# A change to a kernel

A Trainium2 kernel in raw Bass. Each change is traced through the code before it is run; then its result is given, and at the end why.

## The inputs

From the reference program:

~~~python
kernel_name = 'mk_adaln_d1_jaxref_r4_555c22'
~~~

The reference program's inputs, by name, type and shape:

~~~text
L0_attn_x: float32 [4, 512, 512]
L0_attn_Wq: float32 [512, 2048]
L0_attn_bq: float32 [2048]
L0_attn_Wk: float32 [512, 2048]
L0_attn_bk: float32 [2048]
L0_attn_Wv: float32 [512, 2048]
L0_attn_bv: float32 [2048]
L0_attn_Wo: float32 [2048, 512]
L0_attn_bo: float32 [512]
L0_ffn_gate_weight: float32 [8, 512]
L0_ffn_w_gate: float32 [8, 352, 512]
L0_ffn_w_up: float32 [8, 352, 512]
L0_ffn_w_down: float32 [8, 512, 352]
L0_ffn_sw_gate: float32 [704, 512]
L0_ffn_sw_up: float32 [704, 512]
L0_ffn_sw_down: float32 [512, 704]
L0_c: float32 [4, 512]
L0_wmod: float32 [512, 3072]
~~~

## The kernel

This version passes the check below. Parts that the changes do not touch are left out, as marked.

~~~python
from contextlib import ExitStack
import numpy as np
import concourse.bass as bass
from concourse import mybir
F32 = mybir.dt.float32
F32R = mybir.dt.float32r
I32 = mybir.dt.int32
U32 = mybir.dt.uint32
ALU = mybir.AluOpType
ACT = mybir.ActivationFunctionType
AX_X = mybir.AxisListType.X
P = 128
D = 512
DC = D // P
B = 4
T = 512
TT = T // P
NT = B * TT
N = B * T
H = 16
HP = H // 2
HD = H * P
NIT = HP * B
TRI = TT * (TT + 1) // 2 * P
E = 8
F = 352
FC = 3
FK = [P, P, F - 2 * P]
NX = E + 2
WG, WU, WD = 0, DC * F, 2 * DC * F
WE = 2 * DC * F + FC * D
NCH = 4 * NIT
CH = NX * WE // NCH
NSLOT = 2 * NT + E - 1
NB1 = 6
NB2 = NT - NB1
R0 = NT + NB1
Z0 = R0 + NSLOT
NJ = Z0 + NB2
NOH = 40
WGA = F + E
WUA = DC * WGA
# ... lines 43 to 48 left out
EPS = 1e-5
assert CH * NCH == NX * WE and NSLOT % 2 == 1 and R0 % 2 == 0 and NB1 % 2 == 0 and F == sum(FK)
# ... lines 51 to 57 stand in the diff
PT_AT = [0, T, 2 * T]
PT_BANKS = [4, 5, 0]
# ... lines 60 to 78 left out
def half_banks(v):
    return [6, 7, 0, 1, 2, 3, 6] if v == 0 else [BANK_SEQ[(7 * (v - 1) + k) % 8] for k in range(7)]
# ... lines 81 to 86 stand in the diff
    half(0)
    plain(2)
    plain(3)
    for v in range(1, NV):
        half(v)
# ... lines 92 to 111 left out
def adaln_layer(nc, x, wq, bq, wk, bk, wv, bv, wo, bo, gate_t, wexp, c_t, wmod, ident_in, causal_in,
                tri_in, coef_in, out):
    ctx = ExitStack()
    with ctx:
# ... lines 116 to 125 left out
        wx_hi_d = dram("experts_hi", (P, NX * WE))
        wx_lo_d = dram("experts_lo", (P, NX * WE))
        rows_d = dram("ffn_rows", (N, D))
        y_d = dram("slot_results", (NSLOT * P, D))
        bank = [ctx.enter_context(nc.psum_tensor(f"bank{i}", [P, T], F32)) for i in range(8)]
# ... lines 131 to 153 left out
        raw = [chunks(k * DC * 2 * P, "c n", c=DC, n=2 * P) for k in range(2)]
# ... lines 155 to 183 left out
        ring = [k_ring[:, e] for e in range(3)]
        mod_row = {0: q_out[0:B, 2, :], 1: q_out[0:B, 3, :], 3: ct[0][0:B, :], 2: mod_a, 4: mod_a, 5: mod_a}
        xs = [x_in] + [x_later[:, b] for b in range(B - 1)]
        def t_part(j, k, which):
            if j == 1:
                return (h_hi, h_lo)[which][:, (2 * k + 1) * DC:(2 * k + 1) * DC + 2, :]
            at = 6 * which + {3: 0, 4: 2, 2: 4}[j]
# ... lines 191 to 198 left out
        wv_raw = sbuf(s2, "wv_raw", [P, DC, 2 * P])
        q_raw = sbuf(s2, "q_raw", [P, H, 64])
        wv_hi = sbuf(s2, "wv_hi", [P, DC, 2 * P], F32R)
        wv_lo = sbuf(s2, "wv_lo", [P, DC, 2 * P], F32R)
# ... lines 203 to 206 left out
        wo_raw = sbuf(s2, "wo_raw", [P, 2, D])
# ... lines 208 to 219 left out
        wo_hi = sbuf(s2, "wo_hi", [P, 2, D], F32R)
        wo_lo = sbuf(s2, "wo_lo", [P, 2, D], F32R)
        ch_raw = sbuf(s2, "ch_raw", [P, 2, CH])
        ch_hi = sbuf(s2, "ch_hi", [P, 2, CH], F32R)
        ch_lo = sbuf(s2, "ch_lo", [P, 2, CH], F32R)
# ... lines 225 to 233 left out
        h2 = sbuf(s3, "h2", [P, TT, D])
        xin = sbuf(s3, "xin", [P, 2, D])
# ... lines 236 to 238 left out
        g_raw = sbuf(s3, "g_raw", [P, DC, E])
# ... lines 240 to 260 left out
        over = sbuf(s3, "over", [P, E, NT])
# ... lines 262 to 274 left out
        g_hi, g_lo = (w[:, 0:WUA].rearrange("p (c n) -> p c n", c=DC)[:, :, F:WGA] for w in (w_hi, w_lo))
# ... lines 276 to 278 left out
        const_ld = sem("const_ld")
# ... lines 280 to 322 left out
        wv_ld = sem("wv_ld")
        wo_ld = sem("wo_ld")
        k_ld = [sem("k_ld_even"), sem("k_ld_odd")]
        wv_ok = sem("wv_ok")
        wv_hi_ok = sem("wv_hi_ok")
        wo_ok = sem("wo_ok")
        acc_ok = sem("acc_ok")
        q_ld = sem("q_ld")
        q_ok = sem("q_split")
        v_full = sem("v_full")
        v_hi_ok = sem("v_hi_ok")
        v_ok = sem("v_ok")
        s_full = sem("s_full")
# ... lines 336 to 338 left out
        s_exp = sem("s_exp")
# ... lines 340 to 343 left out
        pt_ok = sem("pt_ok")
# ... lines 345 to 348 left out
        wo_add = sem("wo_add")
        ch_ld = [sem("ch_ld0"), sem("ch_ld1")]
        ch_ok = sem("ch_ok")
        ch_st = [sem("ch_st0"), sem("ch_st1")]
        bo_ld = sem("bo_ld")
        mods_ld = [sem(f"mods_ld{b}") for b in range(B)]
        we_ld = [sem(f"shared_ld{k}") for k in range(3)]
# ... lines 356 to 363 left out
        g_hi_ok = sem("g_hi_ok")
        h2_ok = sem("h2_ok")
        h2_st = sem("h2_st")
        g_ok = sem("g_ok")
# ... lines 368 to 370 left out
        xin_ld = [sem("xin_ld0"), sem("xin_ld1")]
        xg_ld = [sem("x_gathered0"), sem("x_gathered1")]
        xt_full = sem("xt_full")
# ... lines 374 to 407 left out
        def wait_apart(eng, *waits):
            waits = [(s, v if isinstance(v, int) else eng.to_reg(v)) for s, v in waits]
            eng.wait_ge(c_ld, 16)
            for s, v in waits:
                eng.wait_ge(s, v)
# ... lines 413 to 416 left out
        def walk_steps(eng, step):
            step(0, 0, True, False)
            with eng.Fori(0, HP - 1) as p:
                for b in range(1, B):
                    step(p, b, False, False)
                step(p + 1, 0, False, False)
            for b in range(1, B):
                step(HP - 1, b, False, b == B - 1)
# ... lines 425 to 431 left out
        rows_t = rows_d.rearrange("(t p) d -> p t d", p=P)
# ... lines 433 to 444 left out
        def _(sp):
# ... lines 446 to 492 left out
            def half(v):
# ... lines 494 to 513 left out
                else:
                    kv = K_NO[v]
                    for k, (done, count, b, h) in enumerate(((k22_ok, kv + 1, b1, 1), (kl_ok, 3 * kv + 1, b0, 0),
                                                             (kl_ok, 3 * kv + 2, b1, 0), (kl_ok, 3 * kv + 3, b0, 1))):
                        e = (4 * kv + k) % 3
                        sp.wait_ge(done, count)
# ... lines 520 to 522 left out
                if v == NV - 3:
                    sp.wait_ge(w_full, 7 * (NV - 2))
                    sp.dma_start(wv_raw[:, :, :], wv_v[:, :, 0:2 * P]).then_inc(wv_ld, 16)
# ... lines 526 to 535 left out
            def load_q(p, b):
                sp.dma_start(q_raw[:, :, :], q_v[:, b, :, bass.ds(p * 64, 64)]).then_inc(q_ld, 16)
            def load_k(n, s):
                sp.dma_start(k_both[s][:, :, :, :].bitcast(F32).rearrange("p k h t -> p (k h t)").unsqueeze(1),
                             k_v[:, bass.ds(n, 1), :]).then_inc(k_ld[s], 16)
# ... lines 541 to 545 left out
            sp.dma_start(wo_raw[:, :, :], wo_v[:, 0:2, :]).then_inc(wo_ld, 16)
            for s in range(2):
                sp.dma_start(ch_raw[:, s, :], wexp[:, s * CH:(s + 1) * CH]).then_inc(ch_ld[s], 16)
            def load_mods(b):
                sp.wait_ge(v_full, (NIT - B + b) * 2 + 2)
                sp.dma_start(mods[:, b, :, :].rearrange("p k d -> p (k d)"),
                             mod_d[b:b + 1, 2 * D:6 * D].to_broadcast([P, 4 * D])).then_inc(mods_ld[b], 16)
            def load_xr(b):
# ... lines 554 to 562 stand in the diff
                    if k == 0:
                        sp.dma_start(w[:, 0:WUA].bitcast(F32).rearrange("p (c n) -> p c n", c=DC)[:, :, 0:F],
                                     wx_d[:, src].rearrange("p (c n) -> p c n", c=DC)).then_inc(we_ld[k], 16)
                    else:
                        to = slice(at + DC * E, end + DC * E)
                        sp.dma_start(w[:, to].bitcast(F32), wx_d[:, src]).then_inc(we_ld[k], 16)
            def step(p, b, first, last):
                n = p * B + b
                tail = b - 1 if isinstance(p, int) and p == HP - 1 else -1
                if tail == 2:
                    sp.wait_ge(wv_ok, HP)
                    sp.wait_ge(q_ok, NIT * 2)
# ... lines 575 to 617 stand in the diff
            walk_steps(sp, step)
            load_mods(3)
            load_xr(3)
            def load_w(e, s):
                sp.dma_start(w_hi[:, s * W1:s * W1 + WE].bitcast(F32), wx_hi_d[:, e * WE:(e + 1) * WE]).then_inc(w_ld[s], 16)
# ... lines 623 to 630 stand in the diff
            sp.wait_ge(y_full, NT)
            load_w(0, 0)
            sp.wait_ge(tab_ok, 1)
            def routed(r, k):
                n = r + R0
                nxt = sp.value_load(tab[0:1, 3, bass.ds(r, 1)], min_val=1, max_val=E + 1)
# ... lines 637 to 646 left out
            def store_y(r, s):
                sp.wait_ge(y_ev, r + 1)
                sp.dma_start(y_t[:, bass.ds(r, 1), :], y_sb[:, s, :].unsqueeze(1)).then_inc(y_st[s], 16)
# ... lines 650 to 661 left out
        def _(pool):
# ... lines 663 to 667 left out
            def sums(i):
# ... lines 669 to 673 left out
                pool.tensor_tensor(s_raw[:, 2], w11, w21, ALU.subtract).then_inc(sum_ok, 1)
                pool.wait_ge(sum_ok, k + 1)
                pool.tensor_tensor(s_raw[:, 1], s_raw[:, 0], w11, ALU.subtract).then_inc(sum_ok, 1)
                pool.wait_ge(sum_ok, k + 3)
                pool.tensor_tensor(s_raw[:, 3], w12, s_raw[:, 1], ALU.subtract).then_inc(sum_ok, 1)
# ... lines 679 to 686 left out
            q_nat_hi = q_hi[:, :, :].rearrange("p h (r j) -> p h r j", j=H)
            q_nat_lo = q_lo[:, :, :].rearrange("p h (r j) -> p h r j", j=H)
            q_in = q_raw[:, :, :].rearrange("p j (h r) -> p h r j", h=2)
            def run(what, base):
                for k, (raw, hi, lo, waits, done) in enumerate(what):
                    wait_apart(pool, *waits)
                    pool.tensor_copy(hi, raw).then_inc(split_hi, 1)
                    pool.wait_ge(split_hi, base + (k + 1))
                    pool.tensor_tensor(lo, raw, hi.bitcast(F32), ALU.subtract).then_inc(done, 1)
            def half(v):
                if v in SUMS:
                    sums(SUMS[v])
                if v in K_NO:
                    if v == NV - 1:
                        pool.wait_ge(w_full, 7 * NV)
                        run([(q_in[:, 0], q_nat_hi[:, 0], q_nat_lo[:, 0], [(q_ld, 16)], q_ok),
                             (q_in[:, 1], q_nat_hi[:, 1], q_nat_lo[:, 1], [], q_ok)], 0)
                    for k, src in ((1, e1_s), (2, ct[0]), (3, ct[1])):
                        n = 4 * K_NO[v] + k
                        e = n % 3
# ... lines 707 to 716 stand in the diff
                pool.wait_ge(k_st[e], 16 * len([k for k in range(4 * NK) if k % 3 == e]))
            def c_pre(b):
                def scaled(t):
                    a = acc[:, b * TT + t, :]
                    pool.wait_ge(wo_add, (NIT - B + b) * TT + t + 1)
                    pool.tensor_tensor(a, a, mods[:, b, 0, :], ALU.mult).then_inc(x1_scaled, 1)
                pool.wait_ge(mods_ld[b], 16)
                scaled(0)
                for t in range(TT):
                    if t + 1 < TT:
                        scaled(t + 1)
                    a = acc[:, b * TT + t, :]
                    pool.wait_ge(x1_scaled, b * TT + t + 1)
                    pool.wait_ge(xr_ld, b * 16 + 16)
                    ins = pool.tensor_tensor(a, a, xr[:, t, :], ALU.add)
                ins.then_inc(x1_ok, 1)
            def c_seed_of(b):
                pool.wait_ge(c_var, b + 1)
                pool.tensor_tensor(rs0[:, :], ve[:, :], mh[:, :], ALU.pow).then_inc(c_seed, 1)
                pool.wait_ge(c_seed, b * C_SEED + 1)
                pool.tensor_tensor(nt1[:, :], rs0[:, :], rs0[:, :], ALU.mult).then_inc(c_seed, 1)
                pool.wait_ge(c_seed, b * C_SEED + 2)
                pool.tensor_tensor(nt2[:, :], nt1[:, :], ve[:, :], ALU.mult).then_inc(c_seed, 1)
                pool.wait_ge(c_seed, b * C_SEED + 3)
                pool.tensor_scalar(nt1[:, :], nt2[:, :], -0.5, 1.5, ALU.mult, ALU.add).then_inc(c_seed, 1)
                pool.wait_ge(c_seed, b * C_SEED + 4)
# ... lines 743 to 785 stand in the diff
            def add_y(t, n, s):
                wait_apart(pool, (y_gb, n + 1))
                pool.tensor_tensor(acc[:, bass.ds(t, 1), :], acc[:, bass.ds(t, 1), :], y_sb[:, s, :].unsqueeze(1),
                                   ALU.add).then_inc(y_add, 1)
            def quad0(b, hidden, first):
# ... lines 791 to 804 left out
            add_shared(NT - 1)
            add_shared(NT)
# ... lines 807 to 813 stand in the diff
                pool.indirect_dma_start(
                    out=xin[:, n % 2, :], out_offset=None, in_=rows_d,
                    in_offset=bass.IndirectOffsetOnAxis(ap=ids[:, r:r + 1], axis=0),
                    bounds_check=N - 1, oob_is_err=True).then_inc(xg_ld[n % 2], 16)
            gather_x(0)
            for n in range(NT + 3, R0 - 2):
# ... lines 820 to 848 left out
        def _(act):
# ... lines 850 to 885 left out
            def batch(b):
# ... lines 887 to 922 left out
            def half(v):
                i, s = HALVES[v]
                kind, pair = UNITS[i]
                if v:
                    act.wait_ge(half_ok, sum_count(v - 1, C11))
                    if v - 1 in K_NO:
                        act.wait_ge(kl_ok, 3 * K_NO[v - 1] + 1)
                else:
                    act.wait_ge(wq0_ok, 1)
                act.wait_ge(w_full, 7 * v + 1)
                act.activation(e1_s, bank[half_banks(v)[0]][:, :], ACT.Copy).then_inc(e1_ok, 1)
                if v in PREPARE:
                    unit_high(PREPARE[v])
                if v == 0:
                    batch(2)
                if v == NV - 3:
                    act.wait_ge(bo_ld, 16)
                    act.wait_ge(ul_ok, 2 * NU)
                    bias_rows(0)
                if v == NV - 2:
                    act.wait_ge(mod_full, 6)
                    bias_rows(3)
                if kind == "k":
                    for k, (done, src) in enumerate(((C22, g_s), (C11, e1_s), (C12, ct[0]), (C21, ct[1]))):
                        n = 4 * K_NO[v] + k
                        if n == 4 * NK - 1:
                            act.activation(ln_rs0[:, 0, 0:1], ident[:, 0:1], ACT.Exp)
                        if n >= 3:
                            act.wait_ge(k_st[n % 3], 16 * (n // 3))
                        elif n == 0:
                            act.wait_ge(t_ok, 8)
                        act.wait_ge(half_ok, sum_count(v, done))
                        act.activation(ring[n % 3][:, 0, :], src, ACT.Copy).then_inc(kh_ok, 1)
            stage1_order(plain, half)
            stage1_over(act)
            def step(p, b, first, last):
                n = p * B + b
                def exps(i, m):
# ... lines 961 to 964 left out
                    for r in rows:
                        at = ROW_AT[r] - ROW_AT[rows[0]]
# ... lines 967 to 970 left out
                    ins.then_inc(s_exp, 1)
# ... lines 972 to 978 left out
                def v_part(g):
                    if g == 0 and not first:
                        act.wait_ge(o_full, n * 2)
                    act.wait_ge(v_full, n * 2 + (g + 1))
# ... lines 983 to 990 left out
                def o_part(h):
                    free = [(wo_full, n * TT)] if h == 0 and not first else []
                    wait_apart(act, *free, (o_full, n * 2 + (h + 1)))
                    act.activation(o_hi[:, h, :], bank[6 + h][:, :], ACT.Identity,
                                   bias=bv_c[:, bass.ds(p * 2 + h, 1)]).then_inc(o_hi_ok, 1)
# ... lines 996 to 1015 left out
                if first:
# ... lines 1017 to 1019 left out
                else:
# ... lines 1021 to 1026 stand in the diff
                o_part(1)
                if not last:
                    exps(1, n + 1)
# ... lines 1030 to 1040 stand in the diff
                    act.activation(lg[:, bass.ds(n, 1), :], bank[0][:, F:WGA].unsqueeze(1), ACT.Copy).then_inc(lg_ok, 1)
                act.activation(gate_s[:, s, :], bank[0][:, 0:F], ACT.Silu).then_inc(silu_ok, 1)
                if prev:
                    ht_part(n - 1)
                if nxt:
                    if not (isinstance(n, int) and n == 0):
# ... lines 1047 to 1053 stand in the diff
                    y_part(n - 1, 1 - s)
            def ht_part(m):
# ... lines 1056 to 1059 left out
            def y_part(m, s):
                act.wait_ge(y_full, m + 1)
                if not (isinstance(m, int) and m < R0 + 2):
                    act.wait_ge(y_st[s], (m - (R0 + s)) * 8)
                act.activation(y_sb[:, s, :], bank[4 + s][:, :], ACT.Copy).then_inc(y_ev, 1)
            def weigh_first(i):
# ... lines 1066 to 1073 stand in the diff
                act.activation(sc[:, tiles, :], ra[:, tiles, :], ACT.Exp).then_inc(rt_exp, 1)
            def quad0(b, first):
                for i in range(TT):
                    n = b * TT + i
                    job(n, i % 2, None if first and i == 0 else "shared", True,
                        n + 3, b + 1 if i == 1 else None, True)
            quad0(0, True)
            with act.Fori(1, B - 1) as b:
                quad0(b, False)
            job(NT - 4, 0, "shared", True, NT - 1, None, True)
            scores(0)
            for n in range(NT - 3, NT):
                job(n, n % 2, "shared", True, n + 3 - NT, None, True)
            scores(1)
            for n in range(NT, R0):
                job(n, n % 2, "shared", True, n + 3 - NT if n + 3 < R0 else None)
            job(R0, 0, "shared", True)
            act.wait_ge(y_add, R0)
# ... lines 1092 to 1105 left out
        def _(pe):
            def mm3(dst, terms):
                k, last = 0, 3 * len(terms) - 1
# ... lines 1109 to 1133 left out
            pe.wait_ge(const_ld, 5 * 16)
# ... lines 1135 to 1160 left out
            def half(v):
                i, s = HALVES[v]
                k = (i + 1) % 2
                to = half_banks(v)
# ... lines 1165 to 1174 left out
                at = 2 * s * DC
# ... lines 1176 to 1181 left out
                def t_rows(j):
                    hi, lo = (t_part(j, s, which) for which in range(2))
# ... lines 1184 to 1220 left out
            def out_tile(m, pair, i, after):
                if i == 0:
                    pe.wait_ge(wo_ok, pair + 1)
                    pe.wait_ge(o_ok, m * 2 + 2)
                if after:
                    pe.wait_ge(*after)
                mm3(bank[out_banks(m)[i]][:, :],
                    [(o_hi[:, h, i * P:(i + 1) * P], o_lo[:, h, i * P:(i + 1) * P],
                      wo_hi[:, h, :], wo_lo[:, h, :]) for h in range(2)]).then_inc(wo_full, 1)
            def step(p, b, first, last):
                n = p * B + b
                def scores(i, m, s):
                    h, rows = i // 3, S_PARTS[i % 3]
                    if i % 3 == 0:
                        if i == 0:
                            to = b if m is n else b + 1
# ... lines 1237 to 1240 left out
                    for r in rows:
                        w = (r + 1) * P
                        at = ROW_AT[r] - ROW_AT[rows[0]]
# ... lines 1244 to 1248 left out
                def values(t):
# ... lines 1250 to 1260 left out
                    if i == 1:
                        ins.then_inc(v_full, 1)
                def turn(h):
                    pe.wait_ge(p_ok, n * 6 + (3 * h + 3))
                    for g, blocks in enumerate(PT_GROUPS):
                        if h or g < 2:
                            if not (first and h == 0):
                                pe.wait_ge(pt_ok, n * 6 + (3 * h + g - 2))
                        else:
                            pe.wait_ge(*((v_ok, 1) if first else (wo_add, n * TT)))
# ... lines 1271 to 1276 left out
                def weigh(h):
                    if not first:
                        pe.wait_ge(o_ok, n * 2 + (h - 1))
                    for g, blocks in enumerate(PT_GROUPS):
                        pe.wait_ge(pt_ok, n * 6 + (3 * h + g + 1))
                        pe.wait_ge(v_ok, n * 2 + (1 if g == 0 else 2))
# ... lines 1283 to 1313 left out
                if not first:
                    values(2)
                    values(3)
# ... lines 1317 to 1327 stand in the diff
                    pe.wait_ge(xt_ok, n)
# ... lines 1329 to 1334 stand in the diff
                if not (isinstance(n, int) and n == 0):
                    pe.wait_ge((silu_ok, mid_ok)[which], n)
                at = (WG, WUA if route else WU)[which]
                width = WGA if route and which == 0 else F
                mm3(bank[which][:, 0:width],
                    [(xt_hi[:, s, c, :], xt_lo[:, s, c, :], w_hi[:, wcol(wofs, at + c * width, width)],
                      w_lo[:, wcol(wofs, at + c * width, width)]) for c in range(DC)])\
                    .then_inc((gt_full, up_full)[which], 1)
# ... lines 1343 to 1354 left out
            def down(m, s, wofs, free, at=WD):
# ... lines 1356 to 1358 left out
                mm3(bank[4 + s][:, :],
                    [(ht_hi[0:FK[f], f, :], ht_lo[0:FK[f], f, :], w_hi[0:FK[f], wcol(wofs, at + f * D, D)],
                      w_lo[0:FK[f], wcol(wofs, at + f * D, D)]) for f in range(FC)]).then_inc(y_full, 1)
            def job(n, s, wofs, prev_ofs, route=False, prev=True, nxt=True, free=None, up_ld=None, prev_at=WD,
                    gathered=False):
                half(n, s, wofs, 0, route)
                if up_ld:
                    pe.wait_ge(*up_ld)
                if prev:
                    turn_mid(n - 1, 1 - s)
                half(n, s, wofs, 1, route)
                if nxt:
# ... lines 1371 to 1393 stand in the diff
            job(3, 1, 0, 0, route=True, free=(y_gb, 1), prev_at=WDA)
            with pe.Fori(2, NT // 2) as j:
                for k in range(2):
                    job(j * 2 + k, k, 0, 0, route=True, free=(y_gb, j * 2 + (k - 2)), prev_at=WDA)
# ... lines 1398 to 1423 left out
            def routed(j):
                for k in range(2):
# ... lines 1426 to 1429 left out
                    at = offset(r)
# ... lines 1431 to 1452 left out
        def _(dve):
# ... lines 1454 to 1503 left out
            def h_low(b, i):
                dve.wait_ge(hhi_ok, b * TT + (i + 1))
                to = (slice(None), slice(b * DC, (b + 1) * DC), slice(i * P, (i + 1) * P))
# ... lines 1507 to 1557 left out
            def half(v):
# ... lines 1559 to 1617 left out
                if v == NV - 2:
# ... lines 1619 to 1621 left out
                    dve.tensor_tensor(wv_lo[:, :, :], wv_raw[:, :, :], wv_hi[:, :, :].bitcast(F32), ALU.subtract)\
                       .then_inc(wv_ok, 1)
# ... lines 1624 to 1635 left out
            def low(dst, src, hi, bias, done):
                if bias is None:
                    dve.tensor_tensor(dst, src, hi.bitcast(F32), ALU.subtract).then_inc(done, 1)
                else:
                    dve.scalar_tensor_tensor(out=dst, in0=src, scalar=bias, in1=hi.bitcast(F32),
                                             op0=ALU.add, op1=ALU.subtract).then_inc(done, 1)
            def step(p, b, first, last):
                n = p * B + b
                def maxima(i, m):
                    h, rows = i // 3, S_PARTS[i % 3]
                    dve.wait_ge(s_full, m * 6 + (i + 1))
# ... lines 1647 to 1654 left out
                    for r in rows:
                        at = ROW_AT[r] - ROW_AT[rows[0]]
# ... lines 1657 to 1663 left out
                def invert(i, m):
                    h, rows = i // 3, S_PARTS[i % 3]
                    dve.wait_ge(s_exp, m * 6 + (i + 1))
# ... lines 1667 to 1672 left out
                def pt_part(h, g):
                    dve.wait_ge(pt_hi_ok, n * 6 + (3 * h + g + 1))
                    cols = slice(PT_AT[g], PT_AT[g] + PT_LEN[g])
                    low(pt_lo[:, h, cols], bank[PT_BANKS[g]][:, 0:PT_LEN[g]], pt_hi[:, h, cols], None, pt_ok)
                def o_part(h):
                    dve.wait_ge(o_hi_ok, n * 2 + (h + 1))
                    low(o_lo[:, h, :], bank[6 + h][:, :], o_hi[:, h, :], bv_c[:, bass.ds(p * 2 + h, 1)], o_ok)
                def add(i):
                    if not first:
# ... lines 1682 to 1688 stand in the diff
                    maxima(0, n)
                    maxima(1, n)
                    invert(0, n)
                if not first:
# ... lines 1693 to 1695 left out
                add(0)
                add(1)
# ... lines 1698 to 1730 stand in the diff
                if not last:
                    invert(0, n + 1)
# ... lines 1733 to 1739 stand in the diff
                dve.wait_ge(wo_full, m * TT + (i + 1))
                t = b * TT + i
                src = bank[out_banks(m)[i]]
                dve.tensor_tensor(acc[:, t, :], acc[:, t, :], src[:, :], ALU.add).then_inc(wo_add, 1)
            def c_stats(b, t):
                dve.wait_ge(x1_ok, b + 1)
                dve.bn_stats(stat[:, t, :], acc[:, b * TT + t, :]).then_inc(c_stat, 1)
            def c_moments(b):
                dve.wait_ge(c_stat, b * TT + TT)
                for t in range(TT):
                    ins = dve.bn_aggr(mv[:, t, :], stat[:, t, :])
                ins.then_inc(c_chain, 1)
                dve.wait_ge(c_chain, b + 1)
                dve.tensor_scalar(ve[:, :], mv[:, :, 1], EPS, None, ALU.add).then_inc(c_var, 1)
# ... lines 1754 to 1775 stand in the diff
                    ins = dve.tensor_tensor(ht_lo[0:FK[f], f, :], bank[3][0:FK[f], f * P:(f + 1) * P],
                                            ht_hi[0:FK[f], f, :].bitcast(F32), ALU.subtract)
                ins.then_inc(ht_ok, 1)
            def gb_row(b):
                return mods[:, bass.ds(b, 1), 3, :]
# ... lines 1781 to 1786 left out
            def job(n, s, prev, nxt, b_prev=None, after_xt=None):
                if prev:
                    ht_part(n - 1)
                dve.wait_ge(up_full, n + 1)
                dve.wait_ge(silu_ok, n + 1)
                if not (isinstance(n, int) and n < 2):
                    dve.wait_ge(ht_full, n - 1)
                dve.tensor_tensor(h_mid[:, s, :], gate_s[:, s, :], bank[1][:, 0:F], ALU.mult).then_inc(mid_ok, 1)
                if nxt:
                    xt_part(n + 1, 1 - s)
                if after_xt:
# ... lines 1798 to 1814 stand in the diff
                    if i == 1:
                        c_moments(b + 2)
                    if i == 2:
                        c_rstd(b + 2)
                        c_rows(b + 2, 0)
# ... lines 1820 to 1836 left out
            def less_max(tiles):
                dve.wait_ge(lg_ok, tiles.stop)
                link(dve.tensor_reduce(r1[:, 0, tiles], lg[:, tiles, :], AX_X, ALU.max))
                dve.tensor_tensor(ra[:, tiles, :], lg[:, tiles, :], bt(r1[:, 0, tiles], tiles),
                                  ALU.subtract).then_inc(rt_sub, 1)
# ... lines 1842 to 1868 left out
            count = bank[7][:, NT * E:2 * NT * E].rearrange("p (t e) -> p e t", e=E)
# ... lines 1870 to 1928 left out
            def table():
                count, odd, all_ = (j_f[:, k, 1:] for k in range(3))
# ... lines 1931 to 1939 left out
                dve.tensor_tensor(tab[:, 4, :], j_f[:, 4, 1:], tab[:, 5, :], ALU.subtract).then_inc(tab_ok, 1)
# ... lines 1941 to 1956 left out
            position(0)
            position(1)
# ... lines 1959 to 1965 stand in the diff
            tile_match(1)
# ... lines 1967 to 1987 left out
            def add_last(i):
                a = h2[:, i % TT, :]
                k = GATHER[i] - NB1
                dve.wait_ge(y_full, Z0 + k + 1)
                dve.tensor_tensor(a, a, bank[4 + (Z0 + k) % 2][:, :], ALU.add).then_inc(y_gb, 1)
                dve.wait_ge(y_gb, R0 + k + 1)
# ... lines 1994 to 2024 left out
        for at, w in ((WG, g), (WU, u)):
# ... lines 2026 to 2057 left out
~~~

## The check

Each version is built for the chip and then run in the instruction-level simulator with its race detector on. The run must end, and the outputs must be finite and agree with the reference within bounds. A version can fail by a data race, a semaphore race, a deadlock, NaN or inf, wrong values, a read of memory that it has not written, or a refusal by the build. The simulator fills memory that was never written with NaN and refuses most reads of bytes that still belong to an earlier tile.

## Change 1, to the kernel above

~~~diff
--- before.py
+++ after.py
@@ -51,7 +51,7 @@
 GATHER = [t for k in range(NB1) for t in (NB1 + k, k)] + list(range(2 * NB1, NT))
 TOKENS_AT = [NT + 2, NT + 3]
 def out_banks(m):
-    return [0, 1, 6, 7] if isinstance(m, int) and m == NIT - 1 else [1, 0, 1, 0]
+    return [6, 7, 4, 5] if isinstance(m, int) and m == NIT - 1 else [1, 0, 1, 0]
 ROUTES = [slice(0, NT - TT), slice(NT - TT, NT)]
 ROW_AT = [r * (r + 1) // 2 * P for r in range(TT)]
 PT_GROUPS = [[(0, 0)], [(1, 0), (3, (TT - 1) * P)], [(2, 0)]]
@@ -81,6 +81,12 @@
 G_SUM, W_SUM, U_SUM, C22, C11, C12, C21 = 1, 2, 3, 4, 5, 6, 7
 def sum_count(v, what):
     return 7 * v + what
+def chunks_of(p, b, first):
+    if first:
+        return 0, 2
+    if isinstance(p, int) and p == HP - 1 and b:
+        return 0, 0
+    return (-2, 2, 7, 12)[b], (4, 5, 5, 4)[b]
 def stage1_order(plain, half):
     plain(0)
     plain(1)
@@ -554,9 +560,9 @@
                 if b:
                     sp.wait_ge(x1_ok, b)
                 sp.dma_start(xr[:, :, :], x_t[:, b * TT:(b + 1) * TT, :]).then_inc(xr_ld, 16)
-            def store_h2(b):
-                sp.wait_ge(h2_ok, b * TT + TT)
-                sp.dma_start(rows_t[:, b * TT:(b + 1) * TT, :], h2[:, :, :]).then_inc(h2_st, 16)
+            def store_h2(b, lo=0, hi=TT):
+                sp.wait_ge(h2_ok, b * TT + hi)
+                sp.dma_start(rows_t[:, b * TT + lo:b * TT + hi, :], h2[:, lo:hi, :]).then_inc(h2_st, 16)
             def load_shared(k, at, end):
                 src = slice(E * WE + at, E * WE + end)
                 for w, wx_d in ((w_hi, wx_hi_d), (w_lo, wx_lo_d)):
@@ -575,43 +581,59 @@
                     sp.dma_start(g_raw[:, :, :], gate_t.rearrange("(c p) e -> p c e", p=P)).then_inc(const_ld, 16)
                     sp.dma_start(tri[:, :], tri_in).then_inc(const_ld, 16)
                     sp.dma_start(coef[:, :], coef_in).then_inc(const_ld, 16)
-                if not last:
-                    if not first:
-                        sp.wait_ge(s_full, n * 6)
-                        load_k(n + 1, (b + 1) % 2)
-                    sp.wait_ge(q_ok, n * 2 + 2)
-                    load_q(p if b < B - 1 else p + 1, (b + 1) % B)
+                at, count = chunks_of(p, b, first)
+                def load_chunk(q):
+                    s = (at + q) % 2
+                    sp.dma_start(ch_raw[:, s, :], wexp[:, bass.ds((p * 18 + (at + q)) * CH, CH)]).then_inc(ch_ld[s], 16)
+                if not first and not last:
+                    sp.wait_ge(s_full, n * 6)
+                    load_k(n + 1, (b + 1) % 2)
+                if first:
+                    sp.wait_ge(q_ok, 2)
+                    load_q(0, 1)
+                if b == 1 and count:
+                    for q in range(2):
+                        sp.wait_ge(ch_ok, p * 18 + (at + q - 1))
+                        load_chunk(q)
+                if tail >= 0:
+                    load_mods(tail)
+                    load_xr(tail)
                 if b == 1 and not (isinstance(p, int) and p == HP - 1):
                     nxt = (p + 1) * 2 * P
                     sp.wait_ge(wv_ok, p + 1)
                     sp.dma_start(wv_raw[:, :, :], wv_v[:, :, bass.ds(nxt, 2 * P)]).then_inc(wv_ld, 16)
                     sp.wait_ge(wo_ok, p + 1)
                     sp.dma_start(wo_raw[:, :, :], wo_v[:, bass.ds((p + 1) * 2, 2), :]).then_inc(wo_ld, 16)
-                for q in range(4):
-                    c, s = n * 4 + q, q % 2
-                    sp.wait_ge(ch_ok, c + 1)
-                    sp.dma_start(wx_hi_d[:, bass.ds(c * CH, CH)], ch_hi[:, s, :].bitcast(F32)).then_inc(ch_st[s], 16)
-                    sp.dma_start(wx_lo_d[:, bass.ds(c * CH, CH)], ch_lo[:, s, :].bitcast(F32)).then_inc(ch_st[s], 16)
-                    if not (last and q >= 2):
-                        sp.dma_start(ch_raw[:, s, :], wexp[:, bass.ds((c + 2) * CH, CH)]).then_inc(ch_ld[s], 16)
-                    if tail >= 0 and q == 0:
-                        load_mods(tail)
-                        if tail < 2:
-                            load_xr(tail)
-                    if last and q == 1:
-                        store_h2(0)
-                        load_xr(tail)
-                        sp.wait_ge(v_full, NIT * 2)
-                        sp.wait_ge(h2_st, 16)
-                        for k in range(2):
-                            sp.dma_start(xin[:, k, :].unsqueeze(1), rows_t[:, k:k + 1, :]).then_inc(xin_ld[k], 16)
-                    if last and q == 2:
-                        sp.wait_ge(v_full, NIT * 2)
-                        for k in range(2):
-                            sp.wait_ge(ch_st[k], 16 * (NCH - 4))
-                        load_shared(0, WG, WU)
-                        load_shared(1, WU, WD)
-                        load_shared(2, WD, WE)
+                def chunk(q):
+                    s, to = (at + q) % 2, bass.ds((p * 18 + (at + q)) * CH, CH)
+                    sp.wait_ge(ch_ok, p * 18 + (at + q + 1))
+                    sp.dma_start(wx_hi_d[:, to], ch_hi[:, s, :].bitcast(F32)).then_inc(ch_st[s], 16)
+                    sp.dma_start(wx_lo_d[:, to], ch_lo[:, s, :].bitcast(F32)).then_inc(ch_st[s], 16)
+                    if not first and (b or q < count - 2):
+                        load_chunk(q + 2)
+                for q in range(min(count, 2)):
+                    chunk(q)
+                if not last and tail != 1:
+                    sp.wait_ge(q_ok, n * 2 + 4)
+                    load_q(p if b < B - 2 else p + 1, (b + 2) % B)
+                for q in range(2, count):
+                    chunk(q)
+                if last:
+                    sp.wait_ge(v_full, (NIT - 1) * 2)
+                    for k in range(2):
+                        store_h2(0, k, k + 1)
+                        sp.wait_ge(h2_st, 16 * (k + 1))
+                        sp.dma_start(xin[:, k, :].unsqueeze(1), rows_t[:, k:k + 1, :]).then_inc(xin_ld[k], 16)
+                    sp.wait_ge(v_full, NIT * 2)
+                    for k in range(2):
+                        sp.wait_ge(ch_st[k], 16 * NCH)
+                    load_shared(0, WG, WU)
+                    load_shared(1, WU, WD)
+                    load_shared(2, WD, WE)
+                    store_h2(0, 2, TT)
+                    sp.wait_ge(h2_st, 16 * 3)
+                    sp.wait_ge(xt_full, 1)
+                    sp.dma_start(xin[:, 0, :].unsqueeze(1), rows_t[:, 2:3, :]).then_inc(xin_ld[0], 16)
             sp.wait_ge(mod_st, 4 * 16)
             for e in range(3):
                 sp.wait_ge(k_st[e], 16 * stored(e, NK))
@@ -623,8 +645,6 @@
                 sp.dma_start(w_lo[:, s * W1:s * W1 + WE].bitcast(F32), wx_lo_d[:, e * WE:(e + 1) * WE]).then_inc(w_ld[s], 16)
             store_h2(1)
             sp.wait_ge(wo_add, NIT * TT)
-            for k in range(2):
-                sp.wait_ge(ch_st[k], 16 * NCH)
             load_w(E + 1, 1)
             store_h2(2)
             store_h2(3)
@@ -707,10 +727,12 @@
                         pool.wait_ge(kh_ok, n + 1)
                         pool.tensor_tensor(ring[e][:, 1, :], src, ring[e][:, 0, :].bitcast(F32),
                                            ALU.subtract).then_inc(kl_ok, 1)
-            SPB = [7, 6, 6, 7]
-            SPP = sum(SPB)
-            def base_of(p, b):
-                return p * SPP + 2 + sum(SPB[:b])
+            def base_of(p, b, first):
+                if isinstance(p, int) and p == HP - 1 and b:
+                    return 28 * p + (7, 9, 11)[b - 1]
+                if first:
+                    return 2
+                return p * 28 + 7 * b
             stage1_order(lambda b: None, half)
             stage1_over(pool)
             for e in range(3):
@@ -743,43 +765,45 @@
                 pool.tensor_tensor(rstd[:, :], nt1[:, :], rs0[:, :], ALU.mult).then_inc(c_seed, 1)
             def step(p, b, first, last):
                 n = p * B + b
-                base = base_of(p, b)
-                k = 0
+                base = base_of(p, b, first)
+                at, count = chunks_of(p, b, first)
                 at_end = isinstance(p, int) and p == HP - 1
                 tail = b - 1 if at_end else -1
+                k = [base]
+                def split(raw, hi, lo, waits, done):
+                    run([(raw, hi, lo, waits, done)], k[0])
+                    k[0] += 1
                 def split_q(h):
-                    run([(q_in[:, h], q_nat_hi[:, h], q_nat_lo[:, h],
-                                [(q_ld, n * 16 + 32), (s_full, n * 6 + (3 * h + 3))], q_ok)], base + k)
+                    split(q_in[:, h], q_nat_hi[:, h], q_nat_lo[:, h],
+                          [(q_ld, n * 16 + 32), (s_full, n * 6 + (3 * h + 3))], q_ok)
+                def chunk(q):
+                    s = (at + q) % 2
+                    waits = [(ch_ld[s], p * 144 + ((at + q) // 2 + 1) * 16)]
+                    if not first:
+                        waits.append((ch_st[s], p * 288 + (at + q) // 2 * 32))
+                    split(ch_raw[:, s, :], ch_hi[:, s, :], ch_lo[:, s, :], waits, ch_ok)
                 if not last:
                     split_q(0)
-                    k += 1
                 if b == 0:
                     waits = [(wo_ld, p * 16 + 16)]
                     if not first:
                         waits.append((wo_full, n * TT))
-                    run([(wo_raw[:, :, :], wo_hi[:, :, :], wo_lo[:, :, :], waits, wo_ok)], base + k)
-                    k += 1
-                for q in range(4):
-                    c, s = n * 4 + q, q % 2
-                    waits = [(ch_ld[s], n * 32 + (q // 2 + 1) * 16)]
-                    if not (first and q < 2):
-                        waits.append((ch_st[s], n * 64 + (q // 2) * 32))
-                    run([(ch_raw[:, s, :], ch_hi[:, s, :], ch_lo[:, s, :], waits, ch_ok)], base + k)
-                    k += 1
-                    if q == 1 and not last:
-                        split_q(1)
-                        k += 1
-                    if q == 1 and b == 3 and not at_end:
-                        run([(wv_raw[:, :, :], wv_hi[:, :, :], wv_lo[:, :, :],
-                                    [(wv_ld, p * 16 + 32), (v_full, n * 2 + 2)], wv_ok)], base + k)
-                        k += 1
-                    if q == 1 and tail == 1:
-                        c_seed_of(0)
+                    split(wo_raw[:, :, :], wo_hi[:, :, :], wo_lo[:, :, :], waits, wo_ok)
+                for q in range(min(count, 2)):
+                    chunk(q)
+                if not last:
+                    split_q(1)
+                if b == 3 and not at_end:
+                    split(wv_raw[:, :, :], wv_hi[:, :, :], wv_lo[:, :, :],
+                          [(wv_ld, p * 16 + 32), (v_full, n * 2 + 2)], wv_ok)
+                if tail == 1:
+                    c_seed_of(0)
+                for q in range(2, count):
+                    chunk(q)
+                if tail >= 0:
+                    c_pre(tail)
                 if last:
                     c_seed_of(1)
-                if tail >= 0:
-                    c_pre(tail)
-                assert at_end or k == SPB[b]
             walk_steps(pool, step)
             pool.wait_ge(wo_add, NIT * TT)
             pool.memset(ones[:, :], 1.0).then_inc(ones_ok, 1)
@@ -807,7 +831,7 @@
             for n in range(NT + 1, NT + 3):
                 add_shared(n)
             pool.wait_ge(ids_ok, 1)
-            pool.wait_ge(h2_st, 16 * B)
+            pool.wait_ge(h2_st, 16 * B + 32)
             def gather_x(r):
                 n = r + R0
                 pool.wait_ge(xt_full, n - 1)
@@ -1021,6 +1045,8 @@
                     v_part(1)
                 for g in range(3):
                     pt_part(1, g)
+                if last:
+                    xt_part(0, 0)
                 o_part(0)
                 if not last:
                     exps(0, n + 1)
@@ -1030,11 +1056,11 @@
                     normalise(0, n + 1)
             def load_xin(m, s, tile):
                 act.dma_start(xin[:, s, :].unsqueeze(1), rows_t[:, bass.ds(tile, 1), :]).then_inc(xin_ld[s], 16)
-            walk_steps(act, step)
             def xt_part(n, s):
                 act.wait_ge(xt_full, n + 1)
                 act.activation(xt_hi[:, s], bank[2][:, :].rearrange("p (c n) -> p c n", c=DC), ACT.Copy)\
                    .then_inc(xt_hi_ok, 1)
+            walk_steps(act, step)
             def job(n, s, prev, nxt, tile=None, batch=None, route=False):
                 act.wait_ge(gt_full, n + 1)
                 if route:
@@ -1047,7 +1073,7 @@
                         act.wait_ge(up_full, n)
                     xt_part(n + 1, 1 - s)
                 if batch is not None:
-                    wait_apart(act, (h2_st, batch * 16 + 16))
+                    wait_apart(act, (h2_st, batch * 16 + 48))
                 if tile is not None:
                     load_xin(n + 3, 1 - s, tile)
                 if prev == "routed":
@@ -1066,8 +1092,6 @@
                 act.wait_ge(g_ld[i % TT], 32 * (i // TT + 1))
                 act.activation(xr[:, i % TT, :], xr[:, i % TT, :], ACT.Copy,
                                scale=top_w[:, 0, GATHER[i]:GATHER[i] + 1]).then_inc(f_w1, 1)
-            xt_part(0, 0)
-            load_xin(2, 0, 2)
             def scores(k):
                 tiles = ROUTES[k]
                 act.wait_ge(rt_sub, k + 1)
@@ -1317,11 +1341,12 @@
                 turn(1)
                 if not last:
                     scores(0, n + 1, there)
+                else:
+                    turn_rows(0, 0, loaded(0, 0, False))
                 weigh(0)
                 if not last:
                     scores(1, n + 1, there)
                 weigh(1)
-            walk_steps(pe, step)
             def turn_rows(n, s, rows_in):
                 pe.wait_ge(*rows_in)
                 if not (isinstance(n, int) and n == 0):
@@ -1329,6 +1354,13 @@
                 for c in range(DC):
                     ins = pe.transpose(bank[2][:, c * P:(c + 1) * P], xin[:, s, c * P:(c + 1) * P], ident[:, :])
                 ins.then_inc(xt_full, 1)
+            def loaded(m, s, gathered):
+                if gathered or isinstance(m, int) and R0 <= m < Z0:
+                    return xg_ld[s], (m - R0 - s) * 8 + 16
+                if isinstance(m, int) and m >= Z0:
+                    return xin_ld[s], R0 * 8 + (m - Z0) // 2 * 16 + 16
+                return xin_ld[s], (m - s) * 8 + 16
+            walk_steps(pe, step)
             def half(n, s, wofs, which, route):
                 if which == 0:
                     pe.wait_ge(xt_ok, n + 1)
@@ -1371,23 +1403,15 @@
                     turn_rows(n + 1, 1 - s, loaded(n + 1, 1 - s, gathered))
                 if prev:
                     down(n - 1, 1 - s, prev_ofs, free, prev_at)
-            def loaded(m, s, gathered):
-                if gathered or isinstance(m, int) and R0 <= m < Z0:
-                    return xg_ld[s], (m - R0 - s) * 8 + 16
-                if isinstance(m, int) and m >= Z0:
-                    return xin_ld[s], R0 * 8 + (m - Z0) // 2 * 16 + 16
-                return xin_ld[s], (m - s) * 8 + 16
-            pe.wait_ge(s_exp, NIT * 6)
-            turn_rows(0, 0, loaded(0, 0, False))
-            out_tile(NIT - 1, HP - 1, 0, (v_ok, 2 * NIT - 1))
-            out_tile(NIT - 1, HP - 1, 1, (v_ok, 2 * NIT))
-            out_tile(NIT - 1, HP - 1, 2, None)
-            out_tile(NIT - 1, HP - 1, 3, None)
-            pe.wait_ge(pt_ok, NIT * 6)
-            pe.wait_ge(wo_add, NIT * TT - 2)
             pe.wait_ge(g_ok, 1)
             pe.wait_ge(we_ld[0], 32)
-            job(0, 0, 0, 0, route=True, prev=False, up_ld=(we_ld[1], 32))
+            half(0, 0, 0, 0, True)
+            for i in range(TT):
+                out_tile(NIT - 1, HP - 1, i, None)
+            pe.wait_ge(we_ld[1], 32)
+            half(0, 0, 0, 1, True)
+            turn_rows(1, 1, loaded(1, 1, False))
+            pe.wait_ge(wo_add, NIT * TT)
             pe.wait_ge(we_ld[2], 32)
             job(1, 1, 0, 0, route=True, prev_at=WDA)
             job(2, 0, 0, 0, route=True, prev_at=WDA)
@@ -1682,7 +1706,6 @@
                         add_out(n - 1, (b - 1) % B, i)
                 norm2 = isinstance(p, int) and p == HP - 1 and b == 2
                 norm3 = isinstance(p, int) and p == HP - 1 and b == 3
-                norm = norm2 or norm3
                 if first:
                     v_part(0)
                     v_part(1)
@@ -1698,33 +1721,36 @@
                 invert(2, n)
                 maxima(3, n)
                 add(2)
-                if norm:
-                    c_stats(b - 2, 0)
                 invert(3, n)
                 maxima(4, n)
                 add(3)
-                if norm:
-                    c_stats(b - 2, 1)
                 invert(4, n)
                 maxima(5, n)
-                if norm3:
-                    c_rows(0, 2)
-                    c_rows(0, 3)
-                if norm:
-                    c_stats(b - 2, 2)
-                    c_stats(b - 2, 3)
-                    c_moments(b - 2)
                 pt_part(0, 0)
                 pt_part(0, 1)
                 invert(5, n)
                 pt_part(0, 2)
+                if norm2:
+                    c_stats(0, 0)
+                    c_stats(0, 1)
+                if norm3:
+                    c_rows(0, 1)
                 if not first:
                     v_part(1)
                 for g in range(3):
                     pt_part(1, g)
                 if not last:
                     maxima(0, n + 1)
+                if norm2:
+                    c_stats(0, 2)
+                    c_stats(0, 3)
+                    c_moments(0)
+                if last:
+                    gate_columns()
+                    xt_part(0, 0)
                 o_part(0)
+                if norm3:
+                    c_rows(0, 2)
                 if not last:
                     maxima(1, n + 1)
                 o_part(1)
@@ -1733,7 +1759,8 @@
                 if norm2:
                     c_rstd(0)
                     c_rows(0, 0)
-                    c_rows(0, 1)
+                if norm3:
+                    c_rows(0, 3)
                 if first:
                     dve.wait_ge(acc_ok, B)
             def add_out(m, b, i):
@@ -1754,22 +1781,23 @@
             def c_rstd(b):
                 dve.wait_ge(c_seed, b * C_SEED + C_SEED)
                 if b:
-                    dve.wait_ge(h2_st, b * 16)
+                    dve.wait_ge(h2_st, b * 16 + 32)
             def c_rows(b, t):
                 dve.scalar_tensor_tensor(out=h2[:, t, :], in0=acc[:, b * TT + t, :], scalar=mv[:, t, 0:1],
                                          in1=mods[:, b, 2, :], op0=ALU.subtract, op1=ALU.mult).then_inc(c_xn, 1)
                 dve.wait_ge(c_xn, b * TT + (t + 1))
                 dve.scalar_tensor_tensor(out=h2[:, t, :], in0=h2[:, t, :], scalar=rstd[:, t:t + 1],
                                          in1=mods[:, b, 1, :], op0=ALU.mult, op1=ALU.add).then_inc(h2_ok, 1)
-            walk_steps(dve, step)
-            dve.wait_ge(const_ld, 16 * 8)
-            dve.tensor_copy(g_hi[:, :, :], g_raw[:, :, :]).then_inc(g_hi_ok, 1)
-            dve.wait_ge(g_hi_ok, 1)
-            dve.tensor_tensor(g_lo[:, :, :], g_raw[:, :, :], g_hi[:, :, :].bitcast(F32), ALU.subtract)\
-                .then_inc(g_ok, 1)
+            def gate_columns():
+                dve.wait_ge(const_ld, 16 * 8)
+                dve.tensor_copy(g_hi[:, :, :], g_raw[:, :, :]).then_inc(g_hi_ok, 1)
+                dve.wait_ge(g_hi_ok, 1)
+                dve.tensor_tensor(g_lo[:, :, :], g_raw[:, :, :], g_hi[:, :, :].bitcast(F32), ALU.subtract)\
+                    .then_inc(g_ok, 1)
             def xt_part(n, s):
                 dve.wait_ge(xt_hi_ok, n + 1)
                 low(xt_lo[:, s], bank[2][:, :].rearrange("p (c n) -> p c n", c=DC), xt_hi[:, s], None, xt_ok)
+            walk_steps(dve, step)
             def ht_part(m):
                 dve.wait_ge(ht_hi_ok, m + 1)
                 for f in range(FC):
@@ -1798,17 +1826,19 @@
                     after_xt()
                 if prev == "shared":
                     y_part(n - 1, 1 - s, b_prev)
-            c_rstd(1)
-            add_out(NIT - 1, B - 1, 0)
-            xt_part(0, 0)
-            for i in range(1, TT):
+            for i in range(TT):
                 add_out(NIT - 1, B - 1, i)
-                c_rows(1, i - 1)
-            c_rows(1, TT - 1)
+            for t in range(TT):
+                c_stats(1, t)
+            c_moments(1)
             def quad0(b):
                 for i in range(TT):
                     n = b * TT + i
                     job(n, i % 2, None if n == 0 else "shared", True, b_prev=b if i else b - 1)
+                    if n == 0:
+                        c_rstd(1)
+                        for t in range(TT):
+                            c_rows(1, t)
                     if i == 0:
                         for t in range(TT):
                             c_stats(b + 2, t)
@@ -1959,7 +1989,7 @@
             parts(0)
             parts(1)
             dve.wait_ge(x1_ok, B)
-            dve.wait_ge(h2_st, 16 * B)
+            dve.wait_ge(h2_st, 16 * B + 32)
             tile_match(0)
             lanes(0, 0)
             shared_job(NT + 2, lambda: lanes(0, 1))
~~~

### Trace

1. Hunks in order.
 - `out_banks(31)` becomes [6,7,4,5].
 - `chunks_of` is new and replaces four expert chunks per step.
 - `store_h2` takes tile bounds, so `h2_st` gets three increments of 16 for batch 0.
 - SP `step`: new order for k, q, chunk, mods and xr loads. At `last`: single-tile stores and loads, `load_shared`, then tiles 2-3 and the load of xin[0] with tile 2.
 - The later `ch_st` wait goes.
 - Pool: new `base_of`, chunk waits, `c_pre` before `c_seed_of(1)`, `h2_st` threshold 96.
 - ACT: `xt_part(0, 0)` inside the last step, batch wait +48, `load_xin(2, 0, 2)` removed.
 - PE: `turn_rows(0,...)` between `turn(1)` and `weigh(0)`. `half(0)` is split around the out tiles. The waits on `s_exp`, `v_ok`, `pt_ok` and `wo_add - 2` go.
 - DVE: stats and rows are spread out, `gate_columns` and `xt_part(0,0)` move into the last step, and `c_stats(1)`/`c_moments(1)` follow the add_outs.

2. Chunk coverage. WE = 2816+1536 = 4352, CH = 43520/128 = 340. First: chunks 0,1. p=0: b=1 gives 2..6, b=2 7..11, b=3 12..15. p=1, b=0: 18-2 = 16..19. p=6, b=3 ends at 108+15 = 123. p=7, b=0 gives 124..127, then none. All 128 appear once. Parity holds because 18p is even.

3. Chunk semaphores. Chunk c needs `ch_ld[c%2]` of (c//2+1)*16: `p * 144 + ((at + q) // 2 + 1) * 16` gives that, and at p=1, at=-2 it is 144 for chunk 16 (9 loads). The store wait for chunk 16 is 288-32 = 256, eight pairs of stores. Raw reloads: b=1 at p=0 waits `ch_ok` 1 then 2 for chunks 2 and 3. b=3 loads up to 18p+17, b=0 loads 18p and 18p+1, and b=1 picks up 18p+2. Nothing is loaded twice or missed.

4. `split_hi` bases. After stage 1 the count is 2. The first step makes q0, wo, two chunks and q1 = 5, reaching 7. b=1: 7 splits to 14. b=2: to 21. b=3: q0, 4 chunks, q1, wv = 7, to 28. p=7, b=0 goes 196 to 203, then two each: bases 203 and 205 match 28*7+7 and +9.

5. q buffer. At n=0 `q_ok` 2 frees it for q(1), then `q_ok` 4 for q(2). At n=29, `q_ok` 62 loads q(31). `tail != 1` stops n=30. The pool at n=30 waits `q_ld` 512 = 32 loads. Closed.

6. Could the tail deadlock? SP at n=31 waits x1_ok 2, which the pool makes in step 30 from wo_add of n=29. `h2_ok` 1 comes from DVE at the end of step 30. So xin[0] arrives, PE does `turn_rows(0,...)`, ACT `xt_part`, DVE `gate_columns` (const_ld 128, issued earlier by SP) and `xt_part`. Pool's `c_seed_of(1)` waits c_var 2, which DVE makes after the out tiles, and PE does not wait for Pool there. No cycle.

7. Bank 2 for `turn_rows(0,...)`, with the `s_exp` wait gone: `turn(1)` has waited `p_ok` n*6+6 = 192. `invert` waits s_exp up to 192. The normalisation between them is left out, but probabilities can only follow the exponentials. Out tiles in banks 6,7 and 4,5 wait `o_ok` 64, the last DVE read of bank 7, which also follows all `pt_part` calls on DVE. The following `down(0)` in bank 4 comes after `wo_add` 128. Closed on the printed lines.

8. `g_hi`/`g_lo` written earlier inside w: DVE has passed `v_part(1)` of n=31, so `v_full` is 64, the same condition SP uses for `load_shared`. xin is now loaded at `v_full` 62 rather than 64. The lines that decide what xin overlays are left out, so this stays open.

9. `h2_st` thresholds. Batch 0 makes 16, 32, 48; batches 1..3 make 64, 80, 96. `c_rstd(1)` waits 48, the ACT batch wait for batch 1 is 64, and the end wait is 96. The values agree. But who orders reads of rows tiles 2 and 3 in batch 0? Tile 2 is read by SP after `sp.wait_ge(h2_st, 16 * 3)`. Tile 3 is read by ACT.

10. ACT job 0: `job(n, i % 2, None..., n + 3, b + 1 if i == 1 else None, True)`, so tile=3 and batch=None. Its waits: `gt_full` 1, then (n=0, so no `up_full`) `xt_part(1, 1)` with `xt_full` 2, then `load_xin(3, 1, 3)`, a DMA reading `rows_t[:, 3:4, :]`. No `h2_st` wait stands there.

11. Does `xt_full` 2 imply the store of tile 3? PE reaches `turn_rows(1, 1, ...)` after `g_ok` 1, `we_ld[0]` 32, `xt_ok` 1, `o_ok` 64, `we_ld[1]` 32 and `xin_ld[1]` 16. The last is tile 1, issued by SP after only `h2_st` 32. Both `we_ld` loads are issued before `store_h2(0, 2, TT)`. `o_ok` 64 is DVE's `o_part(1)`, while `c_rows(0, 3)`, which gives `h2_ok` 4, comes after it on DVE. PE's `wo_add` 128 wait stands after `turn_rows(1, 1)`. So no path carries `h2_ok` 4, still less `h2_st` 48, to ACT.

12. Does queue placement help? Store on SP, load on ACT. The Trainium skill's DMA page says two DMAs are not ordered by engine or queue, and that the completion semaphore is the ordering available. Before the change the whole of `store_h2(0)` was waited for (`h2_st` 16) before xin tile 0 was loaded, so `xt_full` carried it. The split removed that cover for tile 3. The first `h2_st` wait on ACT is at n=1 (64), one job too late.

13. Later reads: tile 4 onward is behind 64, 80 and 96 as fits. Gathers wait 96.

14. Weighing: counts, splits and banks hold. Forecast: the DRAM write of `rows_d` tile 3 by `store_h2(0, 2, TT)` and its read by ACT's `load_xin(3, 1, 3)` have no ordering, on any schedule. The race detector should report it. If the read came first it would also take unwritten bytes, but the missing order is the certain fault. The open xin overlay would be of the same class.

Verdict before the run: it fails with a data race (chance of passing: 6 in 100).

### Result

The version failed with a data race.

~~~text
RaceCondition: Single-core race (core 0)
READ(ffn_rows) without proper synchronization with prior op WRITE(ffn_rows) that updates h2_st to 48, but this READ only waited on h2_st >= 32. Both are SDMA packets (numbered per (queue, engine) ring, over the whole run, in the order their producers registered them): prior is packets on HWDGE queue of SP (qSPDynamicHW) engines 0,1,2,3,4,5,6,7,8,9,10,11,12,13,14,15 (#658 on engine 0); current is packets on HWDGE queue of Activation (qActDynamicHW) engines 0,1,2,3,4,5,6,7,8,9,10,11,12,13,14,15 (#0 on engine 0): different DMA queues, and nothing but a waited semaphore orders packets across queue [cut]
Prior Instruction I-776 :  SP DMACopy wait:S[h2_ok]>=4 out=[dt.float32@ffn_rows_set+131072:[[512, 128], [65536, 2], [1, 512]]] in=[dt.float32@h2_set+1024:[[2048, 128], [512, 2], [1, 512]]] queue=qSPDynamicHW mode=Copy oob_is_err=True cce_op=AluOpType.bypass single_packet=False ant_dge_precooked=True  update:S[h2_st]+=16
Current Instruction I-4314 : ACT DMACopy out=[dt.float32@xin_set+512:[[1024, 128], [1, 512]]] in=[dt.float32@ffn_rows_set+196608:[[512, 128], [1, 512]]] queue=qActDynamicHW mode=Copy oob_is_err=True cce_op=AluOpType.bypass single_packet=False ant_dge_precooked=True  update:S[xin_ld1]+=16
~~~

## Trying a fix

Steps 10 to 12 found this fault: prior I-776 is `store_h2(0, 2, TT)`, raising `h2_st` to 48; current I-4314 is ACT's `load_xin(3, 1, 3)`, covered only to 32. The message is cut after both queues. ACT's job 0 needs a wait for 48, the only uncovered read.

~~~diff
--- before.py
+++ after.py
@@ -1101,5 +1101,5 @@
                     n = b * TT + i
                     job(n, i % 2, None if first and i == 0 else "shared", True,
-                        n + 3, b + 1 if i == 1 else None, True)
+                        n + 3, b + 1 if i == 1 else 0 if first and i == 0 else None, True)
             quad0(0, True)
             with act.Fori(1, B - 1) as b:
~~~

Batch 0 turns into a wait for `h2_st` 0 * 16 + 48 before job 0 issues its load. SP stores tiles 2 and 3 after `h2_ok` 4, which DVE reaches inside the last step without ACT's job 0, so no cycle forms. The increment to 64 follows SP's own wait for 48. The printed later counts agree. A left-out overlay or a hidden later fault remains the main risk, though the xin loads at `v_full` 62 likely ran before the reported read. Chance of passing: 85 in 100.

The patched version passed the check.

The run confirms that a wait for `h2_st` 48 in ACT's job 0 removes the reported race, and that nothing it hid fails this check; the patched version was not run on a chip. The patch cures the fault by ordering the read after the store. ACT's queue stands at that wait until tiles 2 and 3 have landed.

## Why change 1 failed

The deciding rule is in the Trainium skill's DMA page: a DMA that reads what an earlier DMA wrote needs a wait on the first one's completion semaphore. Before the change, one store of all four tiles and `sp.wait_ge(h2_st, 16)` preceded every xin load, so `xt_full` carried the order. A chip has no order between the two DMAs either, so stale rows could be read there; not run.

The trace in hindsight. Steps 10 to 12 decided it, and they hold. Step 7 leaned on left-out normalisation lines for bank 2, and step 8 left the xin overlay open. The patched version keeps both arrangements and passes the check, which settles them for the simulator only. The thresholds of step 9 also stand in it unchanged. The runs showed no second fault.

To carry over. When one store that a single semaphore wait covered is split into parts, list every reader of each part, on other DMA queues too, and check that its wait chain reaches the count of the part it reads.
